# A change to a kernel

A Trainium2 kernel in raw Bass. Each change is traced through the code before it is run; then its result is given, and at the end why.

## The inputs

From the reference program:

~~~python
kernel_name = 'mk_xattn_seq_d1_seqx_r4_cb2d96'
~~~

The reference program's inputs, by name, type and shape:

~~~text
x: float32 [16, 512, 256]
ctx_1024: float32 [16, 1601, 256]
L0_xattn_Wq: float32 [256, 256]
L0_xattn_bq: float32 [256]
L0_xattn_Wk: float32 [256, 256]
L0_xattn_bk: float32 [256]
L0_xattn_Wv: float32 [256, 256]
L0_xattn_bv: float32 [256]
L0_xattn_Wo: float32 [256, 256]
L0_xattn_bo: float32 [256]
L0_xattn_W1: float32 [256, 1024]
L0_xattn_b1: float32 [1024]
L0_xattn_W2: float32 [1024, 256]
L0_xattn_b2: float32 [256]
L0_xattn_ln_q_g: float32 [256]
L0_xattn_ln_q_b: float32 [256]
L0_xattn_ln_ff_g: float32 [256]
L0_xattn_ln_ff_b: float32 [256]
~~~

## The kernel

This version passes the check below. Parts that the changes do not touch are left out, as marked.

~~~python
from contextlib import ExitStack
import concourse.bass as bass
from concourse import mybir
F32 = mybir.dt.float32
BF16 = mybir.dt.bfloat16
I32 = mybir.dt.int32
ACT = mybir.ActivationFunctionType
ALU = mybir.AluOpType
AX = mybir.AxisListType
P = 128
B, LQ, D = 16, 512, 256
LK = 1601
H, DH = 16, 16
FF = 1024
EPS = 1e-5
KC = D // P
FM = FF // P
KT = (LK + P - 1) // P
LAST = LK - (KT - 1) * P
CHUNK = 512
NCH = (LK + CHUNK - 1) // CHUNK
QT = LQ // P
HH = H // 2
UNITS = KT * 2
PARTS = 3
K_ROWS = (0, 0, 0, 1, 1, 2)
Q_ROWS = (0, 1, 2, 0, 1, 0)
STACK = 16 * len(K_ROWS)
ROWS = STACK + PARTS
VH = DH + 1
VW = VH * HH
QH = LQ // 2
# ... lines 33 to 35 left out
N_LOADS = 3 + 3 + 2 + 16
def keys_in(t):
    return P if t < KT - 1 else LAST
def width(c):
    return min(CHUNK, LK - c * CHUNK)
# ... lines 41 to 61 stand in the diff
FIRST = tuple(in_order(p, TURN) for p in PREPARE)
BOTH = tuple(in_order(p, f, TURN) for p, f in zip(PREPARE, FINISH))
LAST_BATCH = (BOTH[0],) + tuple(in_order(f, TURN) for f in FINISH[1:3]) + (FINISH[3],)
PER_BATCH = sum(map(len, BOTH))
PROLOGUE = ([(0, "ctx", (c, kc)) for c in range(NCH) for kc in range(KC)] + [(0, "k", 0), (0, "k", 1)]
            + [(0, "v", 0), (0, "k", 2), (0, "v", 1), (0, "k", 3), (0, "v", 2), (0, "x", 0), (0, "x", 1), (0, "q", 0), (0, "v", 3)]
            + [(1, "k", c) for c in range(NCH)] + [(1, "q", 0)])
BESIDE_MAXIMA = NCH + 1
# ... lines 70 to 81 stand in the diff
    return [step[2:] for step in steps].index((kind, arg))
def products(kind, arg):
# ... lines 84 to 95 stand in the diff
    return found
M_ROWS = QT * 4
TAIL = width(NCH - 1)
M_STEPS = [step for r in range(M_ROWS) for step in [(r, c) for c in range(NCH - 1)] + [(r, None)] * (r % 4 == 3)]
PER_TILE = len(M_STEPS) // KT
assert PER_TILE * KT == len(M_STEPS) and len(M_STEPS) % 2 == 0
M_END = 20
OWN = M_END // 2 * PER_TILE
EARLY = len(M_STEPS) - OWN
# ... lines 105 to 109 left out
def maxima(b, q, slot):
    ahead, m = (1, EARLY + slot) if slot < OWN else (2, slot - OWN)
    if isinstance(b, int) and b == B - 1 and q + ahead >= 4:
        return None
    return b + (q + ahead) // 4, (q + ahead) % 4, m
COST = {"scores": 512, "pv": 2048, "v": 512, "ctx": 256, "x": 256, "h": 256, "turn": 128, "k": 2048, "q": 2048,
        "wo": 1024, "w1": 1024, "w2": 1024}
def plan(steps, opening=False):
    units, slot = [], -EARLY if opening else 0
    for t in range(KT):
        per_tile = PER_TILE + AHEAD * (opening and t < EARLY // AHEAD)
        work = []
        for u in (2 * t, 2 * t + 1):
            work += [(u, "scores", j) for j in range(2)]
            work += [(u, "side", product) for product in products_at(steps, u)]
            work += [(u, "pv", None)] * (u % 2)
        costs = [COST[what[1] if kind == "side" else kind] for _, kind, what in work]
        done, placed, tile = 0, 0, {2 * t: [], 2 * t + 1: []}
        for (u, kind, what), cost in zip(work, costs):
# ... lines 129 to 133 left out
        units += [tile[2 * t], tile[2 * t + 1]]
    return units
# ... lines 136 to 138 left out
class Tally:
    def __init__(self, sem):
        self.sem, self.start, self.here, self.loop = sem, 0, 0, None
    def inc(self, ins):
        self.here += 1
        ins.then_inc(self.sem, 1)
# ... lines 145 to 157 left out
def xattn_kernel(nc, x, ctx, wq, bq, wk, bk, wv, bv, wo, bo, w1, b1, w2, b2, gq, cq, gf, cf, out):
    with ExitStack() as stack:
        def sb(name, shape, dt=F32):
            return stack.enter_context(nc.sbuf_tensor(name, shape, dt))
        def sem(name):
            return stack.enter_context(nc.semaphore(name))
        ident = sb("ident", [P, P])
        wq_sb = sb("wq_sb", [P, KC, D])
        wk_sb = sb("wk_sb", [P, KC, D])
        wv_sb = sb("wv_sb", [P, KC, D])
        wo_sb = sb("wo_sb", [P, 2, D])
        w1_sb = sb("w1_sb", [P, KC, FF])
        w2_sb = sb("w2_sb", [P, FM, D])
        bq_c = sb("bq_c", [P, KC])
        bk_c = sb("bk_c", [P, KC])
        bv_col = sb("bv_col", [P, 2])
        b1_c = sb("b1_c", [P, FM])
        half_b1 = sb("half_b1", [P, FM])
        gq_c, cq_c, gf_c, cf_c = (sb(n, [P, KC]) for n in ("gq_c", "cq_c", "gf_c", "cf_c"))
        bo_row = sb("bo_row", [P, D])
        b2_row = sb("b2_row", [P, D])
        ctx_nat = sb("ctx_nat", [P, 2, 4, D])
        ctxT = sb("ctxT", [P, KC, LK])
        x_nat = sb("x_nat", [P, QT, D])
        qnT = sb("qnT", [P, KC, LQ])
        whole = sb("whole", [P, 2, CHUNK])
        rest = sb("rest", [P, CHUNK])
# ... lines 185 to 189 left out
        chunk_max = sb("chunk_max", [P, M_ROWS, NCH])
        neg_max = sb("neg_max", [P, QT, 4])
        neg_parts = sb("neg_parts", [P, QT, PARTS, 4], BF16)
# ... lines 193 to 199 left out
        stats = sb("stats", [P, QT, 6])
        moments = sb("moments", [P, QT, 2])
        rstd, half_var, newton = (sb(n, [P, QT]) for n in ("rstd", "half_var", "newton"))
        resid = [sb(f"resid{i}", [P, 2, D]) for i in range(2)]
        h_nat = sb("h_nat", [P, 2, D])
        hT = sb("hT", [P, KC, QH])
        tanh_sb = sb("tanh_sb", [P, 2 * QH])
        ffT = sb("ffT", [P, FM, QH])
        scores = stack.enter_context(nc.psum_tensor("scores", [P, 4 * LQ], F32))
        o_ps = stack.enter_context(nc.psum_tensor("o_ps", [P, LQ], F32))
# ... lines 210 to 216 stand in the diff
        late_h = probs[:, 0, 4 * QH:6 * QH].rearrange("p (t d) -> p t d", d=D)
        hT_of, ffT_of, h_of = [hT, late_hT], [ffT, late_ff], [h_nat, late_h]
        def late_bank(step):
            return late_banks[LATE_ACT.index(step) % LATE_RING] if step in LATE_ACT else late_sums[LATE_DVE.index(step)]
# ... lines 221 to 236 left out
        side_read = sem("side_read")
        late_ready = sem("late_ready")
        late_read = sem("late_read")
        late_added = sem("late_added")
        split = sem("split")
        pool_seq = sem("pool_seq")
# ... lines 243 to 256 left out
        h_ready = sem("h_ready")
        mlp_biased = sem("mlp_biased")
        silu_done = sem("silu_done")
# ... lines 260 to 269 left out
        def per_quarter(n, b, q, more):
            return b * (4 * n) + (n * q + more)
# ... lines 272 to 289 left out
        def _(sp):
            def column(dst, src, n, landed):
                with nc.allow_non_contiguous_dma(reason="a bias, once"):
                    sp.dma_start(dst[:, 0:n], src.rearrange("(c p) -> p c", p=P)).then_inc(landed, 16)
            def load_ctx(b, c):
                if b == 0 and c >= 2:
                    dst = ffT[:, 4 * (c - 2):4 * (c - 2) + 4, :]
# ... lines 297 to 299 left out
                    else:
                        sp.dma_start(dst[0:LAST, 0, :], ctx[b, CHUNK * c:LK, :]).then_inc(ctx_beside[c - 2], 16)
# ... lines 302 to 304 left out
                else:
                    sp.dma_start(ctx_nat[0:LAST, c % 2, 0, :], ctx[b, CHUNK * c:LK, :]).then_inc(ctx_landed[c % 2], 16)
# ... lines 307 to 312 left out
            def repeat(b, g):
                wait_apart(sp, placed[g], (b + 1) * (16 * PLACED))
                heads = slice(4 * (g % 2), 4 * (g % 2) + 4)
                for dst, rows in ((k_stack[g // 2], K_ROWS), (q_stack[g // 2], Q_ROWS)):
                    for slot, part in enumerate(rows):
                        first = rows.index(part)
                        if slot != first:
                            sp.dma_start(dst[16 * slot:16 * slot + 16, heads, :],
                                         dst[16 * first:16 * first + 16, heads, :]).then_inc(stack_landed[g], 16)
            def fill_stacks(b, s):
                wait_apart(sp, scores_ready, per_quarter(UNITS, b, 2 * s - 2, 0))
# ... lines 324 to 331 left out
            def place_shift(q, start, k):
                wait_apart(sp, side_read, step_value(start, k))
# ... lines 334 to 338 left out
            def store_y(b, hf, start, k):
                if start is None:
                    sp.wait_ge(late_added, k)
                else:
                    sp.wait_ge(side_read, step_value(start, k))
                sp.dma_start(out[b, QH * hf:QH * (hf + 1), :].rearrange("(t p) d -> p t d", p=P), resid[hf][:, :, :])\
                    .then_inc(y_stored[hf], 16)
            def prologue():
# ... lines 347 to 353 left out
                for dst, src, n in ((bk_c, bk, KC), (bq_c, bq, KC), (gq_c, gq, KC), (cq_c, cq, KC)):
                    column(dst, src, n, loaded_first)
                sp.dma_start(wv_sb[:, :, :], wv.rearrange("(c p) n -> p c n", p=P)).then_inc(loaded, 16)
                for dst, src in ((bo_row, bo), (b2_row, b2)):
                    sp.dma_start(dst[:, :], src.partition_broadcast(P)).then_inc(loaded, 16)
                for e in range(2):
                    for j in range(4):
                        first = 32 * j + 16 * e
                        rows = wo.rearrange("(g e j d) n -> e j d g n", g=2, e=2, j=4)[e, j]
                        sp.dma_start(wo_sb[first:first + 16, :, :], rows).then_inc(loaded, 16)
                        with nc.allow_non_contiguous_dma(reason="a bias, once"):
                            sp.dma_start(bv_col[first:first + 16, :],
                                         bv.rearrange("(g e j d) -> e j d g", g=2, e=2, j=4)[e, j]).then_inc(loaded, 16)
                for dst, src in ((w1_sb, w1), (w2_sb, w2)):
                    sp.dma_start(dst[:, :, :], src.rearrange("(c p) n -> p c n", p=P)).then_inc(loaded, 16)
                for dst, src, n in ((b1_c, b1, FM), (gf_c, gf, KC), (cf_c, cf, KC)):
                    column(dst, src, n, loaded)
                sp.wait_ge(split, NCH)
# ... lines 372 to 377 left out
            def quarter(b, q, start, steps):
                last = isinstance(b, int) and b == B - 1
                kinds = [step[2:] for step in steps]
# ... lines 381 to 384 left out
                if q == 1 and not last:
                    load_ctx(b + 1, 0)
                    load_ctx(b + 1, 1)
                    load_x(b + 1)
                    for c in (2, 3):
                        wait_apart(sp, side_ready, step_value(start, kinds.index(("ctx", (c - 2, KC - 1)))))
                        load_ctx(b + 1, c)
# ... lines 392 to 409 stand in the diff
        @block.gpsimd
        def _(pool):
            seq = Tally(pool_seq)
            def read_parts(b, s, start, k, use):
                n, w = 5 * s + use, width(use) if use < NCH else LQ
                parts, off = (k_parts, CHUNK * use) if use < NCH else (q_parts, 0)
                src, first, second = whole[:, n % 2, 0:w], parts[:, 0, off:off + w], parts[:, 1, off:off + w]
                pool.wait_ge(side_read, step_value(start, k))
                wait(pool, split, b * 10 + n)
                seq.inc(nc.gpsimd.tensor_tensor(rest[:, 0:w], src, first, ALU.subtract))
                seq.inc(nc.gpsimd.tensor_tensor(second, src, first, ALU.subtract))
                pool.wait_ge(pool_seq, seq.value)
                nc.gpsimd.tensor_tensor(parts[:, 2, off:off + w], rest[:, 0:w], second, ALU.subtract).then_inc(split, 1)
            def follow(ins):
                seq.inc(ins)
                wait_apart(pool, pool_seq, seq.value)
            def normalise(src, dst, tiles, ready, first=0):
                y, v, t = (m[:, first:first + tiles] for m in (rstd, half_var, newton))
                for _ in range(3):
                    follow(nc.gpsimd.tensor_tensor(t, y, y, ALU.mult))
                    follow(nc.gpsimd.tensor_tensor(t, t, v, ALU.mult))
                    follow(nc.gpsimd.tensor_scalar(t, t, 1.5, None, ALU.add))
                    follow(nc.gpsimd.tensor_tensor(y, y, t, ALU.mult))
                for n in range(tiles):
                    last = nc.gpsimd.tensor_scalar(dst[:, n, :], src[:, n, :], moments[:, first + n, 0:1],
                                                   rstd[:, first + n:first + n + 1],
                                                   ALU.subtract, ALU.mult)
                last.then_inc(ready, 1)
            def normalise_x(b):
                pool.wait_ge(x_guessed, b + 1)
                normalise(x_nat, x_nat, QT, xn_ready)
            def normalise_sum(b, hf, late=0):
                pool.wait_ge(h_guessed, b * 2 + (hf + 1))
                normalise(resid[hf], h_of[late], 2, h_ready, 2 * late)
            def add_output_bias(b, hf):
                pool.wait_ge(resid_landed[hf], b * 16 + 16)
                nc.gpsimd.tensor_tensor(resid[hf][:, :, :], resid[hf][:, :, :],
                                        bo_row[:, :].unsqueeze(1).broadcast_to((P, 2, D)),
                                        ALU.add).then_inc(resid_ready, 1)
            def add_mlp_bias(b, hf):
                pool.wait_ge(h_ready, b * 2 + (hf + 1))
                nc.gpsimd.tensor_tensor(resid[hf][:, :, :], resid[hf][:, :, :],
                                        b2_row[:, :].unsqueeze(1).broadcast_to((P, 2, D)),
                                        ALU.add).then_inc(mlp_biased, 1)
            def scale_group(b, q):
                pool.wait_ge(inverted, per_quarter(1, b, q, 1))
                if q % 2 == 0:
                    nc.gpsimd.tensor_tensor(attT[:, q // 2, :], o_sb[:, :], denom[:, :], ALU.mult).then_inc(att_ready, 1)
                else:
# ... lines 459 to 468 stand in the diff
                pool.affine_select(out=ident[:, :], in_=ident[:, :], compare_op=ALU.not_equal, fill=1.0, base=0,
                                   pattern=[[-1, P]], channel_multiplier=1).then_inc(ident_made, 1)
                pool.wait_ge(ident_made, 2)
                pool.tensor_copy(ident_bf[:, :], ident[:, :]).then_inc(ident_made, 1)
# ... lines 473 to 475 left out
                for n, (s, kind, arg) in enumerate(PROLOGUE):
                    if (s, kind) == (0, "q") or s == 1:
                        read_parts(0, s, (0, 0), n, arg if kind == "k" else NCH)
                pool.wait_ge(bo_made, 1)
# ... lines 480 to 488 stand in the diff
                    scale_group(b - 1, 3)
                if ("wo", 0) in kinds:
                    for hf in range(2):
                        add_output_bias(b - 1, hf)
                    for hf in range(2):
                        normalise_sum(b - 1, hf)
                        add_mlp_bias(b - 1, hf)
# ... lines 496 to 502 stand in the diff
                scale_group(B - 1, 3)
                for hf in range(2):
                    normalise_sum(B - 1, hf, hf)
                    add_mlp_bias(B - 1, hf)
            walk(pool, prologue, quarter, epilogue, [(seq, POOL_SEQ_PER_BATCH)])
        @block.scalar
        def _(act):
            def halves_step(src, kind, arg, ff, tanh, h):
                if kind == "h":
                    for kc in range(KC):
                        last = nc.scalar.activation(h[:, kc, :], src[:, QH * kc:QH * (kc + 1)], ACT.Identity,
                                                    bias=cf_c[:, kc:kc + 1], scale=gf_c[:, kc:kc + 1])
                    return last
                for half in range(2):
                    m = 2 * arg[1] + half
                    cols = slice(QH * half, QH * (half + 1))
                    nc.scalar.activation(ff[:, m, :], src[:, cols], ACT.Identity, bias=half_b1[:, m:m + 1], scale=0.5)
                    last = nc.scalar.activation(tanh[:, cols], src[:, cols], ACT.Tanh, bias=half_b1[:, m:m + 1], scale=0.5)
                return last
            def late_step(n, kind, arg):
                act.wait_ge(late_ready, LATE.index((kind, arg)) + 1)
                hf = arg if kind == "h" else arg[0]
                turn = 0 if kind == "h" else (4 * arg[0] + arg[1])
                if turn > 1:
                    act.wait_ge(silu_done, (B - 1) * 8 + turn - 1)
                halves_step(late_bank((kind, arg)), kind, arg, ffT_of[hf], late_tanh if turn % 2 else tanh_sb, hT_of[hf])\
                    .then_inc(late_read, 1)
            def side_step(b, s, start, k, kind, arg):
                if kind in ("wo", "w2"):
                    return
                act.wait_ge(side_ready, step_value(start, k))
                if kind == "ctx":
                    c, kc = arg
                    last = nc.scalar.copy(ctxT[:, kc, CHUNK * c:CHUNK * c + width(c)], side[:, 0:width(c)])
                elif kind == "turn":
                    last = nc.scalar.copy(shift_parts[:, :], side[0:4 * PARTS, :])
                elif kind == "x":
                    last = nc.scalar.activation(qnT[:, arg, :], side[:, :], ACT.Identity, bias=cq_c[:, arg:arg + 1],
                                                scale=gq_c[:, arg:arg + 1])
                elif kind == "h":
                    last = halves_step(side, kind, arg, ffT, tanh_sb, hT)
                elif kind == "v":
                    if arg == 0:
                        wait(act, pv_done, per_quarter(KT, b, 2 * s - 2, 0))
                    tiles, rows = tiles_in(arg), keys_in(tiles_in(arg)[-1])
                    dst = v_sb[s][0:rows, tiles[0]:tiles[-1] + 1, 0:VH * HH].rearrange("p t (h e) -> p t h e", e=VH)
                    last = nc.scalar.copy(dst[:, :, :, 0:DH], side[0:rows, 0:P * len(tiles)].rearrange(
                        "p (t h e) -> p t h e", t=len(tiles), e=DH))
                elif kind in ("k", "q"):
                    use = arg if kind == "k" else NCH
                    n, w = 5 * s + use, width(use) if use < NCH else LQ
                    parts, off = (k_parts, CHUNK * use) if kind == "k" else (q_parts, 0)
                    bias, scale = (bk_c[:, s:s + 1], 1.0) if kind == "k" else (bq_c[:, s:s + 1], 1.0 / DH ** 0.5)
                    if kind == "k" and arg == 0:
                        for g in (2 - 2 * s, 3 - 2 * s):
                            wait(act, placed[g], (b + s) * (16 * PLACED))
                    wait(act, split, b * 10 + (n - 1))
                    nc.scalar.activation(whole[:, n % 2, 0:w], side[:, 0:w], ACT.Identity, bias=bias, scale=scale)
                    last = nc.scalar.activation(parts[:, 0, off:off + w], side[:, 0:w], ACT.Identity, bias=bias,
                                                scale=scale)
                else:
                    hf, m2 = arg
                    if m2 > 0:
                        act.wait_ge(silu_done, b * 8 + (4 * hf + m2))
                    last = halves_step(side, kind, arg, ffT, tanh_sb, hT)
                last.then_inc(side_read, 1)
            def copy_group(b, q):
                act.wait_ge(pv_done, per_quarter(KT, b, q, KT))
                wait(act, att_ready, per_quarter(1, b, q, 0))
                nc.scalar.copy(o_sb[:, :], o_ps[:, :]).then_inc(o_copied, 1)
            def prologue():
                for n, (s, kind, arg) in enumerate(PROLOGUE):
# ... lines 575 to 583 left out
                        act.wait_ge(setup_done, 2)
                    side_step(0, s, (0, 0), n, kind, arg)
                    if (s, kind) == (0, "q"):
                        act.wait_ge(split, NCH + 1)
                        place(act, q_stack[0], q_parts, Q_ROWS, 0)
# ... lines 589 to 595 stand in the diff
                    if u == 2:
                        if q > 0:
                            copy_group(b, q - 1)
                        elif not (isinstance(b, int) and b == 0):
                            copy_group(b - 1, 3)
                    act.wait_ge(scores_ready, per_quarter(UNITS, b, q, u + 1))
                    if pair == 0:
                        wait(act, pv_done, per_quarter(KT, b, q, t - 1))
                    nc.scalar.activation(probs[0:rows, (q + t) % 2, 2 * LQ * pair:2 * LQ * (pair + 1)],
# ... lines 605 to 614 stand in the diff
                    late_step(n, kind, arg)
            walk(act, prologue, quarter, epilogue)
        @block.vector
        def _(dve):
            seq = Tally(dve_seq)
            def link(ins):
                seq.inc(ins)
                dve.wait_ge(dve_seq, seq.value)
            def take_moments(src, tiles, stage, guessed, free, first=0):
                y, v = (m[:, first:first + tiles] for m in (rstd, half_var))
                if stage == 0:
                    for n in range(tiles):
                        seq.inc(nc.vector.bn_stats(stats[:, first + n, :], src[:, n, :]))
                elif stage == 1:
# ... lines 629 to 631 left out
                    for n in range(tiles):
                        seq.inc(nc.vector.bn_aggr(moments[:, first + n, :], stats[:, first + n, :]))
                else:
                    dve.wait_ge(dve_seq, seq.value)
                    link(nc.vector.tensor_scalar(v, moments[:, first:first + tiles, 1], EPS, None, ALU.add))
# ... lines 637 to 658 stand in the diff
                    take_moments(resid[hf], 2, stage, h_guessed, [] if hf else [(h_ready, (B - 1) * 2)], 2 * hf)
            def late_silu(hf, m2):
                dve.wait_ge(late_read, LATE_ACT.index(("w1", (hf, m2))) + 1)
                z = ffT_of[hf][:, 2 * m2:2 * m2 + 2, :]
                t = (late_tanh if m2 % 2 else tanh_sb[:, :]).rearrange("p (m q) -> p m q", q=QH)
                nc.vector.scalar_tensor_tensor(z, t, 1.0, z, ALU.add, ALU.mult).then_inc(silu_done, 1)
            def sum_moments(b, start, k, hf, stage):
                if stage == 0:
                    dve.wait_ge(side_read, step_value(start, k))
                free = [(h_ready, b * 2 + hf)] if hf else [(xn_ready, b + 2)]
                take_moments(resid[hf], 2, stage, h_guessed, free)
            def finish_silu(b, start, k, arg):
                hf, m2 = arg
                dve.wait_ge(side_read, step_value(start, k))
                z = ffT[:, 2 * m2:2 * m2 + 2, :].rearrange("p m q -> p (m q)")
                nc.vector.scalar_tensor_tensor(z, tanh_sb[:, :], 1.0, z, ALU.add, ALU.mult).then_inc(silu_done, 1)
            def x_moments(b, stage):
# ... lines 676 to 679 left out
                take_moments(x_nat, QT, stage, x_guessed, free)
            def split_keys(c):
                w, off = width(c), CHUNK * c
                src, parts = whole[:, c % 2, 0:w], [k_parts[:, part, off:off + w] for part in range(PARTS)]
                dve.wait_ge(side_read, PROLOGUE.index((0, "k", c)) + 1)
# ... lines 685 to 689 left out
            def invert_denominators(b, q, stage):
                blocks = denom[:, :].rearrange("p (c r) -> p c r", r=32)
                if stage == 0:
                    dve.wait_ge(o_copied, per_quarter(1, b, q, 1))
                    seq.inc(nc.vector.transpose(denom[:, :], o_sb[:, :]))
                else:
                    dve.wait_ge(dve_seq, seq.value)
                    link(nc.vector.reciprocal(inverse[:, :, 1], blocks[:, :, DH - q % 2]))
                    first = 1 - q % 2
                    nc.vector.transpose(denom[:, :].rearrange("p (c e r) -> p c e r", e=2, r=DH),
                                        inverse[:, :, first:first + 2].unsqueeze(3).broadcast_to((P, LQ // 32, 2, DH)))\
                        .then_inc(inverted, 1)
            def read_rows(b, q, m):
                r, c = M_STEPS[m]
                dve.wait_ge(rows_ready, per_quarter(len(M_STEPS), b, q, m + 1))
                if c is None:
                    dst = chunk_max[:, r - 3:r + 1, NCH - 1]
                    src = rows_ps[:, m % 2, 0:4 * TAIL].rearrange("p (r k) -> p r k", k=TAIL)
                else:
                    dst, src = chunk_max[:, r, c:c + 1], rows_ps[:, m % 2, :]
                nc.vector.tensor_reduce(dst, src, AX.X, ALU.max).then_inc(rows_read, 1)
            def negate_maxima(b, q):
                dve.wait_ge(rows_read, per_quarter(len(M_STEPS), b, q, len(M_STEPS)))
# ... lines 713 to 720 left out
            def prologue():
# ... lines 722 to 724 left out
                for s in range(2):
                    nc.vector.memset(k_stack[s][STACK:ROWS, :, :], 1.0).then_inc(stack_ones, 1)
                    if s == 0:
                        for c in range(NCH):
# ... lines 729 to 737 left out
                nc.vector.tensor_tensor(bo_row[:, :], o_ps[:, 0:D], bo_row[:, :], ALU.add).then_inc(bo_made, 1)
# ... lines 739 to 741 left out
            def quarter(b, q, start, steps):
                first, last = (isinstance(b, int) and b == n for n in (0, B - 1))
                bm, qm = (b, q + 1) if q < 3 else (b + 1, 0)
                for u, work in enumerate(plan(steps, b == q == 0)):
# ... lines 746 to 748 left out
                    if u in (2, 3) and not (first and q == 0):
                        invert_denominators(*((b, q - 1) if q > 0 else (b - 1, 3)), u - 2)
                    if q == 1 and not last and X_UNIT <= u < X_UNIT + STAGES:
                        x_moments(b + 1, u - X_UNIT)
                    for k, kind, arg in at(steps, u - 1):
                        if kind == "w1":
                            finish_silu(b - 1, start, k, arg)
                    for k, (_, end, kind, arg) in enumerate(steps):
                        if kind == "wo" and end < u < end + STAGES:
# ... lines 758 to 760 left out
                    if u == M_END - 1 and not (last and q == 3):
                        negate_maxima(bm, qm)
                    for k, kind, arg in at(steps, u):
                        if kind in ("wo", "w2"):
                            add_step(b - 1, start, k, kind, arg)
                        if kind == "wo":
                            sum_moments(b - 1, start, k, arg, 0)
            def epilogue(start):
                for stage in range(2):
                    invert_denominators(B - 1, 3, stage)
                for hf in range(2):
                    late_sum("wo", hf)
                    late_moments(hf)
# ... lines 774 to 781 stand in the diff
            side_bank = side
# ... lines 783 to 792 stand in the diff
                            pe.wait_ge(late_read, LATE_ACT.index(("h", hf)) + 1)
                    if kind == "ctx":
                        if b == 0 and arg[0] >= 2:
                            pe.wait_ge(ctx_beside[arg[0] - 2], 16)
                        else:
                            pe.wait_ge(ctx_landed[arg[0] % 2], 16 if b == 0 else b * 32 - 16 + 16 * (arg[0] // 2 + 1))
                    elif kind == "turn":
                        pe.wait_ge(max_negated, b)
                    elif kind == "x":
                        pe.wait_ge(xn_ready, b + 1)
                    elif kind == "wo":
                        pe.wait_ge(att_ready, b * 4 + 4)
# ... lines 805 to 811 stand in the diff
                    place_of = ffT[:, 4 * (c - 2):4 * (c - 2) + 4, :] if b == 0 and c >= 2 else ctx_nat[:, c % 2, :, :]
                    ins = nc.tensor.transpose(side[:, P * t:P * t + rows], place_of[0:rows, t, P * j:P * (j + 1)],
                                              ident[0:rows, 0:rows])
                elif kind == "turn":
                    ins = nc.tensor.matmul(side[0:4 * PARTS, P * i:P * (i + 1)],
                                           neg_parts[:, i, :, :].rearrange("p a h -> p (a h)"), ident_bf[:, :],
                                           start=True, stop=True)
                elif kind == "x":
                    ins = nc.tensor.transpose(side[:, P * i:P * (i + 1)], x_nat[:, i, P * arg:P * (arg + 1)], ident[:, :])
                elif kind == "k":
                    ins = nc.tensor.matmul(side[:, 0:width(arg)], wk_sb[:, j, P * s:P * (s + 1)],
                                           ctxT[:, j, CHUNK * arg:CHUNK * arg + width(arg)],
                                           start=(j == 0), stop=(j == KC - 1))
                elif kind == "q":
                    ins = nc.tensor.matmul(side[:, :], wq_sb[:, j, P * s:P * (s + 1)], qnT[:, j, :],
                                           start=(j == 0), stop=(j == KC - 1))
                elif kind == "v":
                    rows, t = keys_in(i), i - 4 * arg
                    ins = nc.tensor.matmul(side[0:rows, P * t:P * (t + 1)], ctxT[:, j, P * i:P * i + rows],
                                           wv_sb[:, j, P * s:P * (s + 1)], start=(j == 0), stop=(j == KC - 1))
                elif kind == "wo":
                    q0 = QH * arg + P * i
                    ins = nc.tensor.matmul(side[:, D * i:D * (i + 1)], attT[:, j, q0:q0 + P], wo_sb[:, j, :],
                                           start=(j == 0), stop=(j == 1))
                elif kind == "h":
                    ins = nc.tensor.transpose(side[:, QH * i + P * j:QH * i + P * (j + 1)], h_of[hf][:, j, P * i:P * (i + 1)],
                                              ident[:, :])
                elif kind == "w1":
                    m = 2 * arg[1] + i
# ... lines 841 to 847 stand in the diff
            def side_step(b, s, start, k, kind, arg):
                todo = products(kind, arg)
                for n, product in enumerate(todo):
                    side_product(b, s, start, k, kind, arg, product, n, n == len(todo) - 1)
            def make_rows(b, q, m):
# ... lines 853 to 857 left out
                wait(pe, rows_read, per_quarter(len(M_STEPS), b, q, m - 1))
                for row in [r] if c is not None else range(r - 3, r + 1):
                    t, h = row // 4, 4 * (q % 2) + row % 4
                    k0, w, d0 = (CHUNK * c, CHUNK, 0) if c is not None else (CHUNK * (NCH - 1), TAIL, TAIL * (row - r + 3))
                    last = nc.tensor.matmul(rows_ps[:, m % 2, d0:d0 + w], q_stack[s][0:STACK, h, P * t:P * (t + 1)],
                                            k_stack[s][0:STACK, h, k0:k0 + w], start=True, stop=True)
                last.then_inc(rows_ready, 1)
            def make_scores(b, q, u, n):
                t, s = u // 2, q // 2
                if n == 0:
                    if u == 0:
                        pe.wait_ge(shift_landed, per_quarter(16 * PARTS, b, q, 16 * PARTS))
                    wait(pe, exp_done, per_quarter(UNITS, b, q, u - 1))
                j = 2 * (u % 2) + n
                h = 4 * (q % 2) + j
                ins = nc.tensor.matmul(scores[0:keys_in(t), LQ * j:LQ * (j + 1)],
                                       k_stack[s][:, h, P * t:P * t + keys_in(t)], q_stack[s][:, h, :],
                                       start=True, stop=True)
                if n == 1:
                    ins.then_inc(scores_ready, 1)
            def multiply_v(b, q, t):
                pe.wait_ge(exp_done, per_quarter(UNITS, b, q, 2 * t + 2))
                if t == 0:
                    wait(pe, o_copied, per_quarter(1, b, q, 0))
# ... lines 882 to 884 left out
                for j in range(4):
                    col = VH * (4 * (q % 2) + j) - DH * (q % 2)
                    last = nc.tensor.matmul(o_ps[32 * j:32 * j + 32, :], v_sb[q // 2][0:rows, t, col:col + 32],
                                            probs[0:rows, (q + t) % 2, LQ * j:LQ * (j + 1)],
                                            start=(t == 0), stop=(t == KT - 1))
                last.then_inc(pv_done, 1)
            def prologue():
                pe.wait_ge(ident_made, 3)
                m, beside = 0, len(PROLOGUE) - BESIDE_MAXIMA
                for n, (s, kind, arg) in enumerate(PROLOGUE):
# ... lines 895 to 898 left out
                    if n == beside:
                        pe.wait_ge(bv_spread, 3)
                        for g in range(2):
                            last = nc.tensor.matmul(o_ps[:, 0:D], probs[:, 0, P * g:P * (g + 1)], wo_sb[:, g, :],
                                                    start=(g == 0), stop=(g == 1))
                        last.then_inc(bo_product, 1)
# ... lines 905 to 908 left out
                    side_step(0, s, (0, 0), n, kind, arg)
                for m in range(m, len(M_STEPS)):
                    make_rows(0, 0, m)
                side_step(1, None, (0, BEFORE - 1), 0, "turn", 0)
                pe.wait_ge(stack_ones, 2)
# ... lines 914 to 920 stand in the diff
                            make_scores(b, q, u, arg)
                        elif what == "max":
# ... lines 923 to 935 stand in the diff
                            multiply_v(b, q - 1, KT - 1)
                        elif not (isinstance(b, int) and b == 0):
                            multiply_v(b - 1, 3, KT - 1)
            def epilogue(start):
                multiply_v(B - 1, 3, KT - 1)
                pe.wait_ge(rows_read, B * 4 * len(M_STEPS))
                pe.wait_ge(side_read, step_value(start, -1))
                for kind, arg in LATE:
                    todo = products(kind, arg)
                    for n, product in enumerate(todo):
                        side_product(B - 1, None, None, None, kind, arg, product, n, n == len(todo) - 1, late=True)
# ... lines 947 to 950 left out
def kernel(**inputs):
# ... lines 952 to 960 left out
    args.append(nc.dram_tensor("out", (B, LQ, D), F32, kind="ExternalOutput").ap())
    xattn_kernel(nc, *args)
    return run_bass_kernel_spmd(nc, [arrays], core_ids=[0]).results[0]["out"]
~~~

## The check

Each version is built for the chip and then run in the instruction-level simulator with its race detector on. The run must end, and the outputs must be finite and agree with the reference within bounds. A version can fail by a data race, a semaphore race, a deadlock, NaN or inf, wrong values, a read of memory that it has not written, or a refusal by the build. The simulator fills memory that was never written with NaN and refuses most reads of bytes that still belong to an earlier tile.

## Change 1, to the kernel above

~~~diff
--- before.py
+++ after.py
@@ -41,21 +41,22 @@
 def tiles_in(c):
     return range(4 * c, min(4 * c + 4, KT))
 PREPARE = (
-    [(0, 1, "v", 0), (2, 3, "v", 1), (4, 5, "v", 2), (11, 11, "v", 3)],
-    [(u, u, "ctx", (n // KC, n % KC)) for n, u in enumerate((0, 1, 2, 3, 5, 6, 7, 8))]
-    + [(12, 13, "k", 0), (14, 15, "k", 1), (16, 17, "k", 2), (18, 18, "k", 3), (19, 19, "x", 0), (20, 20, "x", 1),
-       (24, 24, "q", 0)],
-    [(0, 1, "v", 0), (2, 3, "v", 1), (4, 5, "v", 2), (6, 6, "v", 3)],
-    [(0, 1, "k", 0), (2, 3, "k", 1), (4, 5, "k", 2), (6, 6, "k", 3), (8, 9, "q", 0)],
+    [(0, 2, "v", (1, 0)), (3, 5, "v", (1, 1)), (9, 11, "v", (1, 2)), (12, 12, "v", (1, 3))],
+    [(u, u, "ctx", (n // KC, n % KC)) for n, u in enumerate((0, 1, 2, 3, 6, 7, 8, 9))]
+    + [(10, 11, "k", (0, 0)), (12, 13, "k", (0, 1)), (14, 15, "k", (0, 2)), (16, 16, "k", (0, 3)), (17, 17, "x", 0),
+       (18, 18, "x", 1), (19, 21, "q", 0)],
+    [(4, 6, "v", (0, 0)), (8, 9, "v", (0, 1)), (12, 14, "v", (0, 2)), (18, 18, "v", (0, 3)), (20, 21, "k", (1, 0)),
+     (23, 24, "k", (1, 1))],
+    [(0, 1, "k", (1, 2)), (2, 2, "k", (1, 3)), (5, 7, "q", 1)],
 )
-PREPARED = ((0, 1), (1, 0), (1, 0), (1, 1))
 FINISH = (
-    [(8, 9, "wo", 0), (18, 18, "h", 0), (20, 21, "wo", 1), (24, 24, "w1", (0, 0))],
-    [(10, 10, "w1", (0, 1))],
-    [(8, 8, "w1", (0, 2)), (10, 10, "w1", (0, 3)), (13, 15, "w2", 0), (17, 17, "h", 1), (18, 19, "w1", (1, 0)),
-     (20, 21, "w1", (1, 1))],
-    [(11, 12, "w1", (1, 2)), (14, 15, "w1", (1, 3)), (18, 20, "w2", 1)],
+    [(6, 8, "wo", 0), (13, 14, "wo", 1), (16, 16, "h", 0), (17, 18, "w1", (0, 0)), (19, 21, "w1", (0, 1)),
+     (23, 24, "w1", (0, 2))],
+    [(4, 5, "w1", (0, 3)), (23, 25, "w2", (0, 0))],
+    [(0, 3, "w2", (0, 1)), (7, 7, "h", 1), (10, 11, "w1", (1, 0)), (15, 17, "w1", (1, 1))],
+    [(3, 4, "w1", (1, 2)), (8, 10, "w1", (1, 3)), (12, 16, "w2", (1, 0)), (17, 21, "w2", (1, 1))],
 )
+FINISHING = ("wo", "h", "w1", "w2")
 TURN = [(22, 22, "turn", 0)]
 def in_order(*lists):
     return sorted(sum(lists, []), key=lambda step: step[:2])
@@ -70,12 +71,16 @@
 BEFORE = len(PROLOGUE) + 1
 LATER = BEFORE + sum(map(len, FIRST)) - PER_BATCH
 LATE = ([("wo", 0), ("wo", 1), ("h", 0)] + [("w1", (0, m)) for m in range(4)] + [("h", 1)]
-        + [("w1", (1, m)) for m in range(4)] + [("w2", 0), ("w2", 1)])
+        + [("w1", (1, m)) for m in range(4)] + [("w2", (hf, i)) for hf in range(2) for i in range(2)])
 LATE_ACT = [step for step in LATE if step[0] in ("h", "w1")]
 LATE_DVE = [step for step in LATE if step[0] in ("wo", "w2")]
 LATE_RING = 3
 def starts(first, quarters):
     return [first + sum(map(len, quarters[:q])) for q in range(4)]
+def half_of(kind, arg):
+    return arg if kind in ("k", "v") else (arg, 0) if kind == "q" else (None, arg)
+def batch_of(b, kind, arg):
+    return b - 1 if kind in FINISHING else b if kind == "v" and arg[0] == 1 else b + 1
 def at(steps, u):
     return [(n, kind, arg) for n, (_, last, kind, arg) in enumerate(steps) if last == u]
 def index(steps, kind, arg):
@@ -84,12 +89,12 @@
     if kind in ("v", "ctx"):
         c = arg if kind == "v" else arg[0]
         return [(t, kc) for t in tiles_in(c) for kc in (range(KC) if kind == "v" else [arg[1]])]
-    first, second = {"turn": (QT, 1), "x": (QT, 1), "k": (1, KC), "q": (1, KC), "wo": (2, 2), "h": (KC, 2), "w1": (2, KC), "w2": (2, FM)}[kind]
+    first, second = {"turn": (QT, 1), "x": (QT, 1), "k": (1, KC), "q": (1, KC), "wo": (2, 2), "h": (KC, 2), "w1": (2, KC), "w2": (1, FM)}[kind]
     return [(i, j) for i in range(first) for j in range(second)]
 def products_at(steps, u):
     found = []
     for n, (first, last, kind, arg) in enumerate(steps):
-        todo, units = products(kind, arg), last - first + 1
+        todo, units = products(kind, half_of(kind, arg)[1]), last - first + 1
         for k, product in enumerate(todo):
             if first + k * units // len(todo) == u:
                 found.append((n, kind, arg, product, k, k == len(todo) - 1))
@@ -210,7 +215,8 @@
         side = stack.enter_context(nc.psum_tensor("side", [P, CHUNK], F32))
         rows_ps = stack.enter_context(nc.psum_tensor("rows_ps", [P, 2, CHUNK], F32))
         late_banks = [scores[:, CHUNK * 2:CHUNK * 3], scores[:, CHUNK * 3:CHUNK * 4], side[:, :]]
-        late_sums = [scores[:, 0:CHUNK], scores[:, CHUNK:CHUNK * 2], rows_ps[:, 0, :], rows_ps[:, 1, :]]
+        late_sums = [scores[:, 0:CHUNK], scores[:, CHUNK:CHUNK * 2], rows_ps[:, 0, :], rows_ps[:, 1, :], o_ps[:, :],
+                     scores[:, 0:CHUNK]]
         late_ff = probs[:, 1, :].rearrange("p (m q) -> p m q", q=QH)
         late_tanh = probs[:, 0, 0:2 * QH]
         late_hT = probs[:, 0, 2 * QH:4 * QH].rearrange("p (c q) -> p c q", q=QH)
@@ -392,18 +398,18 @@
                 if q == 2:
                     if not last:
                         fill_stacks(b + 1, 0)
-                    if ("w2", 0) in kinds:
-                        store_y(b - 1, 0, start, kinds.index(("w2", 0)))
+                    if ("w2", (0, 1)) in kinds:
+                        store_y(b - 1, 0, start, kinds.index(("w2", (0, 1))))
                 if q == 3:
                     load_resid(b, 0)
-                    if ("w2", 1) in kinds:
-                        store_y(b - 1, 1, start, kinds.index(("w2", 1)))
+                    if ("w2", (1, 1)) in kinds:
+                        store_y(b - 1, 1, start, kinds.index(("w2", (1, 1))))
                 if ("turn", 0) in kinds:
                     place_shift((q + 1) % 4, start, kinds.index(("turn", 0)))
             def epilogue(start):
                 load_resid(B - 1, 1)
                 for hf in range(2):
-                    store_y(B - 1, hf, None, LATE_DVE.index(("w2", hf)) + 1)
+                    store_y(B - 1, hf, None, LATE_DVE.index(("w2", (hf, 1))) + 1)
                 for hf in range(2):
                     sp.wait_ge(y_stored[hf], 16 * B)
             walk(sp, prologue, quarter, epilogue)
@@ -459,10 +465,11 @@
                     follow(nc.gpsimd.tensor_tensor(o_sb[:, :], o_sb[:, :], denom[:, :], ALU.mult))
                     nc.gpsimd.tensor_tensor(attT[:, q // 2, :], attT[:, q // 2, :], o_sb[:, :], ALU.add)\
                         .then_inc(att_ready, 1)
-            def splits(b, s, start, steps):
+            def splits(b, start, steps):
                 for k, (_, _, kind, arg) in enumerate(steps):
                     if kind in ("k", "q"):
-                        read_parts(b, s, start, k, arg if kind == "k" else NCH)
+                        s, c = half_of(kind, arg)
+                        read_parts(b, s, start, k, c if kind == "k" else NCH)
             def prologue():
                 pool.memset(ident[:, :], 0.0).then_inc(ident_made, 1)
                 pool.wait_ge(ident_made, 1)
@@ -480,9 +487,8 @@
                 pool.wait_ge(loaded, 16 * N_LOADS)
             def quarter(b, q, start, steps):
                 kinds = [step[2:] for step in steps]
-                ahead, s = PREPARED[q]
                 if q == 3:
-                    splits(b + ahead, s, start, steps)
+                    splits(b + 1, start, steps)
                 if q > 0:
                     scale_group(b, q - 1)
                 elif not (isinstance(b, int) and b == 0):
@@ -496,7 +502,7 @@
                 if ("x", 0) in kinds:
                     normalise_x(b + 1)
                 if q != 3:
-                    splits(b + ahead, s, start, steps)
+                    splits(b + 1, start, steps)
             def epilogue(start):
                 for hf in range(2):
                     add_output_bias(B - 1, hf)
@@ -589,7 +595,6 @@
                 n = len(PROLOGUE)
                 side_step(0, 0, (0, n), 0, "turn", 0)
             def quarter(b, q, start, steps):
-                ahead, s = PREPARED[q]
                 for u in range(UNITS):
                     t, pair = u // 2, u % 2
                     rows = keys_in(t)
@@ -605,10 +610,8 @@
                                          scores[0:rows, 2 * LQ * pair:2 * LQ * (pair + 1)], ACT.Exp)\
                         .then_inc(exp_done, 1)
                     for k, kind, arg in at(steps, u):
-                        if kind in ("h", "w1"):
-                            side_step(b - 1, None, start, k, kind, arg)
-                        else:
-                            side_step(b + ahead, s, start, k, kind, arg)
+                        s, c = half_of(kind, arg)
+                        side_step(batch_of(b, kind, arg), s, start, k, kind, c)
             def epilogue(start):
                 copy_group(B - 1, 3)
                 for n, (kind, arg) in enumerate(LATE_ACT):
@@ -637,22 +640,28 @@
                     link(nc.vector.tensor_scalar(y.bitcast(I32), v.bitcast(I32), -0.5, float(0x5F3759DF),
                                                  ALU.mult, ALU.add))
                     nc.vector.tensor_scalar(v, v, -0.5, None, ALU.mult).then_inc(guessed, 1)
-            def add_step(b, start, k, kind, hf):
+            def add_sum(kind, arg, sums):
+                if kind == "wo":
+                    dst, sums = resid[arg][:, :, :], sums[:, :].rearrange("p (t d) -> p t d", d=D)
+                else:
+                    dst, sums = resid[arg[0]][:, arg[1], :], sums[:, 0:D]
+                return nc.vector.tensor_tensor(dst, sums, dst, ALU.add)
+            def add_step(b, start, k, kind, arg):
+                hf = arg if kind == "wo" else arg[0]
                 dve.wait_ge(side_ready, step_value(start, k))
                 if kind == "wo":
                     dve.wait_ge(resid_ready, b * 2 + (hf + 1))
                 else:
                     dve.wait_ge(mlp_biased, b * 2 + (hf + 1))
-                nc.vector.tensor_tensor(resid[hf][:, :, :], side[:, :].rearrange("p (t d) -> p t d", d=D),
-                                        resid[hf][:, :, :], ALU.add).then_inc(side_read, 1)
-            def late_sum(kind, hf):
-                dve.wait_ge(late_ready, LATE.index((kind, hf)) + 1)
+                add_sum(kind, arg, side).then_inc(side_read, 1)
+            def late_sum(kind, arg):
+                hf = arg if kind == "wo" else arg[0]
+                dve.wait_ge(late_ready, LATE.index((kind, arg)) + 1)
                 if kind == "wo":
                     dve.wait_ge(resid_ready, (B - 1) * 2 + (hf + 1))
                 else:
                     dve.wait_ge(mlp_biased, (B - 1) * 2 + (hf + 1))
-                nc.vector.tensor_tensor(resid[hf][:, :, :], late_bank((kind, hf)).rearrange("p (t d) -> p t d", d=D),
-                                        resid[hf][:, :, :], ALU.add).then_inc(late_added, 1)
+                add_sum(kind, arg, late_bank((kind, arg))).then_inc(late_added, 1)
             def late_moments(hf):
                 dve.wait_ge(late_added, LATE_DVE.index(("wo", hf)) + 1)
                 for stage in range(STAGES):
@@ -774,8 +783,8 @@
                 for kind, arg in LATE_ACT:
                     if kind == "w1":
                         late_silu(*arg)
-                for hf in range(2):
-                    late_sum("w2", hf)
+                for kind, arg in LATE_DVE[2:]:
+                    late_sum(kind, arg)
             walk(dve, prologue, quarter, epilogue, [(seq, DVE_SEQ_PER_BATCH)])
         @block.tensor
         def _(pe):
@@ -783,10 +792,12 @@
             def side_product(b, s, start, k, kind, arg, product, n, last, late=False):
                 i, j = product
                 side = late_bank((kind, arg)) if late else side_bank
-                hf = 0 if not late else arg[0] if kind == "w1" else arg
+                hf = 0 if not late else arg[0] if kind in ("w1", "w2") else arg
                 if n == 0:
                     if not late:
                         wait(pe, side_read, step_value(start, k - 1))
+                    elif (kind, arg) == LATE_DVE[-1]:
+                        pe.wait_ge(late_added, 1)
                     elif (kind, arg) in LATE_ACT:
                         wait(pe, late_read, LATE_ACT.index((kind, arg)) + 1 - LATE_RING)
                         if kind == "w1":
@@ -805,7 +816,7 @@
                     elif kind == "h":
                         pe.wait_ge(h_ready, b * 2 + (arg + 1))
                     elif kind == "w2":
-                        pe.wait_ge(silu_done, b * 8 + 4 * (arg + 1))
+                        pe.wait_ge(silu_done, b * 8 + 4 * (arg[0] + 1))
                 if kind == "ctx":
                     c, rows = arg[0], keys_in(i)
                     t = i - 4 * c
@@ -841,7 +852,8 @@
                     ins = nc.tensor.matmul(side[:, QH * i:QH * (i + 1)], w1_sb[:, j, P * m:P * (m + 1)], hT_of[hf][:, j, :],
                                            start=(j == 0), stop=(j == KC - 1))
                 else:
-                    ins = nc.tensor.matmul(side[:, D * i:D * (i + 1)], ffT_of[hf][:, j, P * i:P * (i + 1)], w2_sb[:, j, :],
+                    t = arg[1]
+                    ins = nc.tensor.matmul(side[:, 0:D], ffT_of[hf][:, j, P * t:P * (t + 1)], w2_sb[:, j, :],
                                            start=(j == 0), stop=(j == FM - 1))
                 if last:
                     ins.then_inc(late_ready if late else side_ready, 1)
@@ -914,7 +926,6 @@
                 pe.wait_ge(ones_set, 2)
             def quarter(b, q, start, steps):
                 bm, qm = (b, q + 1) if q < 3 else (b + 1, 0)
-                ahead, s = PREPARED[q]
                 for u, work in enumerate(plan(steps, b == q == 0)):
                     for what, arg in work:
                         if what == "scores":
@@ -923,13 +934,10 @@
                             if maxima(b, q, arg):
                                 make_rows(*maxima(b, q, arg))
                         elif what == "side":
-                            kind = arg[1]
-                            if kind == "turn":
-                                side_product(per_quarter(1, bm, qm, 1), None, start, *arg)
-                            elif kind in ("wo", "h", "w1", "w2"):
-                                side_product(b - 1, None, start, *arg)
-                            else:
-                                side_product(b + ahead, s, start, *arg)
+                            k, kind, which, product, n, last = arg
+                            half, c = half_of(kind, which)
+                            b_of = per_quarter(1, bm, qm, 1) if kind == "turn" else batch_of(b, kind, which)
+                            side_product(b_of, half, start, k, kind, c, product, n, last)
                         elif u > 1:
                             multiply_v(b, q, u // 2 - 1)
                         elif q > 0:
~~~

### Trace

1. Hunks in order.
 - `PREPARE`/`FINISH`: new unit intervals. k and v arguments become (half, chunk), `q` becomes 0/1, and each `w2` is split into (half, tile). In quarter 0, `wo 1` now precedes `h 0`. `PREPARED` goes.
 - `LATE`: four `w2` steps. `half_of` and `batch_of` are added.
 - `products`: `w2` becomes 8 products. `products_at` strips the half.
 - `late_sums`: six entries, adding `o_ps` and a reuse of `scores[:, 0:CHUNK]`.
 - SP: `store_y` keyed on `("w2", (hf, 1))`.
 - Pool: `splits` takes its half per step.
 - ACT: `side_step` dispatch by `half_of`/`batch_of`.
 - DVE: `add_sum` adds one resid tile per `w2`; the late sums follow `LATE_DVE[2:]`.
 - PE: `late_added` wait, `silu_done` threshold with `arg[0]`, `w2` into `side[:, 0:D]`, and new dispatch.

2. Interval overlap on the single `side` bank.
 - Quarter 0: v 0-2, v 3-5, wo 6-8, v 9-11, v 12, wo 13-14, h 16, w1 17-18, w1 19-21, turn 22, w1 23-24.
 - Quarter 1: ctx 0-3, w1 4-5, ctx 6-9, k 10-16, x 17 and 18, q 19-21, turn 22, w2 23-25.
 - Quarter 2: w2 0-3, v 4-6, h 7, v 8-9, w1 10-11, v 12-14, w1 15-17, v 18, k 20-21, turn 22, k 23-24.
 - Quarter 3: k 0-1, k 2, w1 3-4, q 5-7, w1 8-10, w2 12-16, w2 17-21, turn 22.
 - No two intersect, and each step's first product waits for `side_read` of step k-1. The bank is safe.

3. Batches and counts. Prepare steps number 4+15+6+3 = 28, as before (4+15+4+5). Finish steps are 6+2+4+4 = 16 against 14, the two extra being `w2`. `PER_BATCH` is computed from the lists. `batch_of` gives v half 1 batch b, FINISHING steps b-1 and the rest b+1. `turn` uses its own value on PE. On ACT, the `turn` branch uses only `start` and `k`. This closes.

4. k half 1 now starts in quarter 2 and overwrites `k_parts`. Could half 0 still be waiting to be placed? ACT waits `placed[g]` for g in (0, 1) at (b'+1)*16*PLACED with b' = b+1. Those copies belong to `fill_stacks(b + 1, 0)`, issued at the head of SP's q == 2, before `store_y`. Its scores wait is for quarters 0 and 1 of b, so it does not need k half 1. The body of the fill is left out, but the printed waits form no cycle. Split numbers run n = 5, 6 in quarter 2 and 7, 8, 9 in quarter 3, in order.

5. v writes. v half 0 for b+1 waits for `pv_done` of b*52+26, reached by `multiply_v(b, 1, 12)` at unit 1 of quarter 2. Its first step is at unit 4. v half 1 of b waits for b*52, reached at unit 1 of quarter 0, and ACT's step is at unit 2. ctxT is overwritten only in quarter 1, after v half 1 ends at unit 12 of quarter 0. This closes.

6. x path. Pool runs `normalise_x(b + 1)` before the quarter's splits, and ACT's k(0, 2) at unit 15 needs a split from Pool. That requires DVE's x moments before about unit 15. `X_UNIT` is in lines left out, so no finding is drawn.

7. `w2` halves. `add_sum` reads `side[:, 0:D]` into `resid[hf][:, t, :]`: shapes [128, 256] on both sides, with one PSUM input. `mlp_biased` is b*2+hf+1. The final sums (0, 1) and (1, 1) lie in quarters 2 and 3, where `store_y` looks them up. PE needs `silu_done` of b*8+4 for half 0; w1(0, 3) ends in quarter 1 at unit 5, before w2(0, 0) at 23. w1(1, 0) rewrites ffT at unit 10 of quarter 2, after w2(0, 1) ends at unit 3. This closes.

8. `h_nat`: who orders its two uses in a batch?
 - Pool in quarter 0 runs `for hf in range(2): normalise_sum(b - 1, hf)`. Both calls have late=0, so both write `h_of[0]`, which is `h_nat`.
 - The only wait in `normalise_sum` is `pool.wait_ge(h_guessed, b * 2 + (hf + 1))`. After it come the `follow` waits, on Pool's own semaphore.
 - PE reads `h_nat` for half 0 in step `h 0` through `h_of[hf][:, j, P * i:P * (i + 1)]`: four transposes.
 - The question is whether `h_guessed` for half 1 implies those four reads are over.

9. Old schedule: h 0 was at unit 18 and wo 1 at 20-21. PE's wo 1 waited for `side_read` of h 0, which ACT increments after `side_ready` of the last transpose. DVE's wo 1 add waited for `side_ready` of wo 1, and half 1's moments followed. So `h_guessed` for half 1 came after the transposes: the order hung on the step order.

10. New schedule, b = 1, quarter 0, finishing batch 0. wo 0 ends at 8, wo 1 at 14, h 0 is at 16.
 - DVE adds wo 1 at u = 14 and runs `sum_moments(..., 0)`. The later stages run at `end < u < end + STAGES`. `take_moments` shows stages 0, 1 and a final one, suggesting units 15 and 16.
 - For half 1, `free = [(h_ready, b * 2 + hf)]` with b = 0, so `h_ready` >= 1. That says Pool finished writing half 0, not that PE read it.
 - Pool receives `h_guessed` >= 2, does three Newton rounds, then writes `dst[:, n, :]` of `h_nat`.
 - PE in unit 16 waits for `h_ready` >= 1 and starts reading. Once it rises, PE's reads and Pool's second write are both permitted.

11. Could another chain supply the order?
 - `add_mlp_bias(b - 1, 0)` between the calls waits only for `h_ready`.
 - `side_read` of h 0 is not awaited by Pool before half 1; Pool's `side_read` waits are in `read_parts`, and quarter 0 has no k or q steps.
 - DVE's first `side_read` wait past h 0 is for w1(0, 0), ending at 18, so at u = 19, after the moments under the three-stage reading.
 - DVE's row reads give a chain through `rows_ready`. In tile 8 the work costs 1024 (scores) + 1024 (h) + 1024 + 512 (w1) + 2048 (pv) = 5632. The four maxima are spread over it, so quarter marks are near 1408 and 2816. The first falls in unit 16, before the last transpose (the transposes run from 1024 to 2048), and the second in unit 17. The placement lines are left out, but row maxima read in unit 16 would not cover the last transpose.
 - So no printed wait puts the last transposes before Pool's write. If Pool wins, h 0 gets half 1's rows and values are wrong too, but the unordered access is met first.

12. Epilogue. Half 1 uses `late_h`, so step 8's hazard is absent there. `late_sums[5]` repeats `scores[:, 0:CHUNK]`; the last w2 waits for `late_added` >= 1, which is the wo 0 add. `o_ps` at index 4 was copied out before `att_ready` allowed wo. Both close.

13. Weighing. Bank intervals, split order, v, ffT, stores and late banks close. The fault is in `h_nat`: putting wo 1 ahead of h 0 left nothing ordering PE's transposes of half 0 before Pool's normalised half 1. It recurs for each finished batch except the last, first at batch 1, quarter 0. The Trainium skill's architecture overview states that the engines are independent and that unsynchronised access to the same memory is a real hazard. The forecast is a data race on SBUF `h_nat`. The remaining doubt rests on the unseen `STAGES` and row placement.

Verdict before the run: it fails with a data race (chance of passing: 8 in 100).

### Result

The version failed with a data race.

~~~text
RaceCondition: Single-core race (core 0)
WRITE(h_nat) without proper synchronization with prior op READ(h_nat) which is PE instruction #1095, but this WRITE is only synchronized with PE instructions through #1094.
Prior Instruction I-22772 :  PE Matmult wait:S[h_ready]>=1 out=[dt.float32@side_set:[[512, 128], [1, 128]]] in=[dt.float32@ident_set:[[128, 128], [1, 128]], dt.float32@h_nat_set:[[512, 128], [1, 128]]] start_tensor_calc=True stop_tensor_calc=True is_transpose=True tile_size=(128, 128) tile_position=(0, 0) 
Current Instruction I-2878 :  PL TensorScalarPtr wait:S[pool_seq]>=82 out=[dt.float32@h_nat_set:[[512, 128], [1, 256]]] in=[dt.float32@resid1_set:[[512, 128], [1, 256]], dt.float32@moments_set:[[8, 128], [1, 1]], dt.float32@rstd_set:[[4, 128], [1, 1]]] op0=AluOpType.subtract reverse0=False op1=AluOpType.mult reverse1=False apply_transpose=False is_tensor_scalar_addr=False is_scalar_tensor_tensor=False is_tensor_tensor_scan=False negate_second_output=False 
~~~

## Trying a fix

Steps 8 to 11 found it: the read is PE #1095, a transpose of `h_nat`; the write is Pool's `TensorScalarPtr` on `resid1`, ordered only through PE #1094. Pool must await `side_read` of `("h", 0)` before half 1, which keeps the new step order; the epilogue's `late_h` needs nothing.

~~~diff
--- before.py
+++ after.py
@@ -498,4 +498,6 @@
                         add_output_bias(b - 1, hf)
                     for hf in range(2):
+                        if hf == 1:
+                            pool.wait_ge(side_read, step_value(start, kinds.index(("h", 0))))
                         normalise_sum(b - 1, hf)
                         add_mlp_bias(b - 1, hf)
~~~

ACT raises `side_read` for `h 0` after the last transpose's `side_ready`, so all four reads precede Pool's half 1 write. Half 0 and its bias come before the wait, so no cycle shows, and no Pool sequence count changes. The next half 0 write follows `h 1` through the `wo 0` sum. The risks are a second fault hidden behind this one and the left-out x and stack waits, now reached with Pool further behind. A pass is likely. Chance of passing: 83 in 100.

The patched version passed the check.

The pass confirms that waiting for `h 0` removes the race and opens no deadlock; it was not run on a chip. The patch cures the fault and keeps the whole schedule. "Pool must await `side_read`" is too strong: `side_ready` of `h 0` would cover the reads too, without waiting for ACT's copy. Pool gives up overlapping the half 1 write with `h 0`. The forecast's doubt about the x and stack waits rested on left-out lines.

## Why change 1 failed

The deciding rule comes from the code's waits and the message: a buffer's next writer has to be ordered after its readers, and `h_ready` marks only the writer's end. Before the change, the step order alone protected `h_nat`, with h 0 ahead of wo 1. The Trainium skill's architecture overview calls unsynchronised access by independent engines a real hazard, so a chip could transpose half 1's rows for half 0; not run.

The trace in hindsight. Steps 8 to 10 decided it, reaching the real cause.
- Step 11, "512 (w1)" and "= 5632", is false: `COST` gives w1 1024 per product and unit 17 holds two w1 products, so w1 is 2048 and the tile 7168. "near 1408 and 2816" should, as quarter marks, be 1792 and 3584, but the maxima are not placed at quarter marks: the first comes in unit 16 before the transposes and the second in unit 17.
- Step 7, "rewrites ffT at unit 10", is false: ACT writes at the step's last unit, 11; the check still closes.

Steps 4, 6, 10 and 11 leaned on left-out lines: the stack filling, `X_UNIT`, `STAGES` and row placement. The message settles the last two: #1095 carries the `h_ready` wait, so it is the first transpose of `h 0`, and even that one is unordered. In the simulator the patched version's pass also settles the doubts in steps 4 and 6.

To carry over. When a schedule table swaps two steps, list each buffer that two halves share and trace what makes the second write wait for the first half's readers; a wait on the first write's completion, like `h_ready` here, does not cover them.
